# A change to a kernel

A Trainium2 kernel in raw Bass for eight cores. Each change is traced through the code before it is run; then its result is given, and at the end why.

## The inputs

From the reference program:

~~~python
kernel_name = 'mk_seq_preln_d1_jaxref_r4_0e1c33'
~~~

The reference program's inputs, by name, type and shape, before any split over the cores:

~~~text
L0_attn_x: float32 [4, 2048, 256]
L0_attn_Wq: float32 [256, 256]
L0_attn_Wm: float32 [256, 256]
L0_attn_W1: float32 [256, 512]
L0_attn_W2: float32 [512, 256]
L0_attn_g1: float32 [256]
L0_attn_b1: float32 [256]
L0_attn_g2: float32 [256]
L0_attn_b2: float32 [256]
L0_ffn_sim_matrix: float32 [256, 8]
L0_ffn_gates: float32 [8]
L0_ffn_q_proj: float32 [8, 256, 128]
L0_ffn_k_proj: float32 [8, 256, 128]
L0_ffn_v_proj: float32 [8, 256, 128]
L0_ffn_o_proj: float32 [8, 128, 256]
~~~

## The kernel

This version passes the check below. Parts that the changes do not touch are left out, as marked.

~~~python
from contextlib import ExitStack
import numpy as np
import concourse.bass as bass
from concourse import mybir
ALU = mybir.AluOpType
ACT = mybir.ActivationFunctionType
F32 = mybir.dt.float32
F32R = mybir.dt.float32r
AX_X = mybir.AxisListType.X
P = 128
TILES = 4
BLOCK = P * TILES
# ... lines 13 to 18 left out
ALL = LENGTH // P
# ... lines 20 to 22 left out
PAIR = PAIR_TILES * P
# ... lines 24 to 33 left out
        self.sem, self.per = sem, per
    def at(self, n, k=None):
        return max(0, n * self.per + (self.per if k is None else k))
class Tally:
    def __init__(self, sem, counts):
        self.sem, self.counts = sem, counts
    def at(self, n, k=None):
        if n < 0:
            return 0
        return max(0, sum(self.counts[:n]) + (self.counts[n] if k is None else k))
# ... lines 44 to 69 left out
def stage1(nc, t, sems):
# ... lines 71 to 73 left out
    ident, ones = t["ident"], t["ones"]
# ... lines 75 to 78 left out
    with ExitStack() as st:
# ... lines 80 to 120 left out
        xT_in = [[c.sem(f"xT_in{b}_{h}") for h in range(2)] for b in range(NB)]
# ... lines 122 to 165 left out
        fold_lo = c.sem("fold_lo")
# ... lines 167 to 201 left out
        def gpsimd(pool):
            pool.memset(ones[:, :], 1.0).then_inc(ones_set, 1)
# ... lines 204 to 271 left out
        def vector(dve):
# ... lines 273 to 292 left out
            def features(b, bank):
                dve.wait_ge(exp_ready.sem, exp_ready.at(b, bank + 1))
                first = b * TILES + 2 * bank
                dve.scalar_tensor_tensor(out=by_half(feat[:, first:first + 2, :]), in0=values(b, 2 * bank), scalar=0.0,
# ... lines 297 to 343 left out
            dve.tensor_tensor(g_lo[:, :, :], misc[1][:, :].rearrange("p (h n) -> p h n", h=2), g_hi[:, :, :].bitcast(F32),
                              ALU.subtract).then_inc(fold_lo, 1)
            for half in range(2):
                dve.wait_ge(fold_hi, 2 + half)
                dve.tensor_tensor(gw_lo[:, half, :], gw_bank(half), gw_hi[:, half, :].bitcast(F32),
                                  ALU.subtract).then_inc(fold_lo, 1)
# ... lines 350 to 430 left out
        def tensor(pe):
# ... lines 432 to 453 left out
            def sim_norms():
                pe.wait_ge(sim_squared, 1)
                pe.wait_ge(wq_split, 1)
                for half in range(2):
                    last = pe.matmul(misc[0][:, 0:E], ones[:, :], simsq[:, half, :], start=(half == 0), stop=(half == 1))
# ... lines 459 to 469 left out
                    pe.wait_ge(wm_in, 16)
                    for nh in range(2):
                        for half in range(2):
                            last = pe.transpose(misc[1][:, nh * C + half * P:nh * C + (half + 1) * P],
                                                wm[:, half, nh * P:(nh + 1) * P], ident[:, :])
                else:
                    half = b - 1
                    pe.wait_ge(ww_copied, b)
                    pe.wait_ge(w1_in, 16)
                    for nh in range(2):
                        last = pe.matmul(misc[1][:, :], wmT[:, nh, half * P:(half + 1) * P], w1[:, nh, :],
                                         start=(nh == 0), stop=(nh == 1))
                last.then_inc(ww_steps, 1)
            pe.wait_ge(ones_set, 1)
            pe.wait_ge(wq_in, 16)
            for half in range(2):
                last = pe.matmul(misc[0][:, 0:C], ones[:, :], wq_raw[:, half, :], start=(half == 0), stop=(half == 1))
            last.then_inc(wq_sum, 1)
            pe.wait_ge(wq_split, 3)
            project_q(0)
            sim_norms()
            fold_weights(0)
            project_q(1)
            values_keys(0)
            fold_weights(1)
            project_q(2)
            values_keys(1)
            fold_weights(2)
            turn_features()
            project_q(3)
            values_keys(2)
            values_keys(3)
            pe.wait_ge(ks_steps, 3)
            pe.wait_ge(featT_copied, 1)
            for half in range(2):
                out = den_bank[:, half, :]
                pe.matmul(out, ones[0:1, :], epsrow[:, 0:FIRST * P], start=True, stop=False)
                last = pe.matmul(out, kshead[:, half, :], featT[:, half, :], start=False, stop=True)
            last.then_inc(den_done, 1)
            pe.wait_ge(kv_masked, 1)
            for half in range(2):
                last = pe.transpose(kvT_bank[:, half, :], kv[:, half, :], ident[:, :])
            last.then_inc(kv_turned, 1)
            pe.wait_ge(ks_steps, 5)
            for half in range(2):
                last = pe.matmul(misc[0][:, half * P:(half + 1) * P], ones[:, :], ksdiag[:, half, :], start=True, stop=True)
            last.then_inc(ks_bcast, 1)
            pe.wait_ge(kvT_copied, 1)
            pe.wait_ge(ww_copied, 3)
            for half in range(2):
                last = pe.matmul(misc[1][:, half * C:(half + 1) * C], kvT[:, half, :], wm[:, half, :], start=True, stop=True)
            last.then_inc(g_done, 1)
            pe.wait_ge(q_copied.sem, q_copied.at(NB - 1))
            for half in range(2):
                pe.matmul(gw_bank(half), kvT[:, half, :], ww[:, half, :], start=True, stop=True).then_inc(gw_done, 1)
# ... lines 525 to 531 stand in the diff
PE_PLAN = """expert:0 hidden+2:0 hidden+2:1 expert:1 expert:2 qk_transpose-1 expert:3 expert:4 expert:5 message+2 mlp+2:0
    h2_transpose+1 expert:6 expert:7 mlp+2:1 expert:8 gate+1 expert:9 gate_transpose+1 expert:10 expert:11
    f_transpose+3 expert:12 expert:13 expert:14 expert:15"""
PE_END = """expert:0 hidden+2:0 expert:1 expert:2 hidden+2:1 expert:3 attend:4 attend:0 message+2 qk_transpose-1 attend:5
    attend:1 expert:4 expert:5 expert:6 attend:6 mlp+2:0 mlp+2:1 h2_transpose+1 expert:7 expert:8 expert:9
    gate+1 expert:10 attend:7 gate_transpose+1 attend:8 attend:2 expert:11 expert:12 expert:13 expert:14
    expert:15 attend:3 f_transpose+3"""
DVE_START = """stats:0:0 den+1:0 stats:0:1 den+1:1 aggr:0 den+1:2 hidden_low:0 hidden_low:1 f_low+1 stats:1:0 stats:1:1 aggr:1
    centre:0 centre:1 add:0 stats:2:0 add:1 stats:2:1 aggr:2 low_weights+3 low_weights+4 stats+1:0:0 stats+1:0:1
    aggr+1:0 hidden_low+1:0 den+2:0 h2_low logits hidden_low+1:1 router:0 router:1 router:2 den+2:1 den+2:2
    router:3 router:4 router:5 router:6 combine:2 combine:3 stats+1:1:0 stats+1:1:1 aggr+1:1 combine:4 combine:5
    low_weights+5 centre+1:0 centre+1:1 f_low+2 add+1:0 add+1:1 stats+1:2:0 stats+1:2:1 aggr+1:2 low_weights+6
    low_weights+7 hidden_low+2:0 hidden_low+2:1 den+3:0 den+3:1 stats+2:0:0 stats+2:0:1 den+3:2 aggr+2:0
    h2_low+1 stats+2:1:0 stats+2:1:1 combine:6 combine:7 combine:8 combine:9 aggr+2:1 logits+1 centre+2:0
    centre+2:1 combine:10 combine:11 router+1:0 add+2:0 router+1:1 combine:12 f_low+3 add+2:1 stats+2:2:0
    stats+2:2:1 aggr+2:2 router+1:2 router+1:3 combine:13 router+1:4 combine:14 router+1:5 router+1:6 combine:15"""
DVE_PLAN = """combine:2 combine:3 qk_low-1 hidden_low+2:0 hidden_low+2:1 den+3:0 den+3:1 stats+2:0:0 combine:4 stats+2:0:1
    den+3:2 aggr+2:0 combine:5 combine:6 h2_low+1 stats+2:1:0 stats+2:1:1 combine:7 combine:8 aggr+2:1 combine:9
    logits+1 centre+2:0 centre+2:1 combine:10 combine:11 router+1:0 add+2:0 router+1:1 combine:12 f_low+3
    add+2:1 stats+2:2:0 stats+2:2:1 router+1:2 aggr+2:2 router+1:3 combine:13 router+1:4 combine:14 router+1:5
    router+1:6 combine:15"""
DVE_END = """attend:4 combine:2 attend:0 combine:3 hidden_low+2:0 qk_low-1 combine:4 den+3:0 hidden_low+2:1 stats+2:0:0
    stats+2:0:1 den+3:1 den+3:2 aggr+2:0 attend:5 combine:5 attend:1 h2_low+1 combine:6 combine:7 centre+2:0
    stats+2:1:0 combine:8 combine:9 logits+1 aggr+2:1 attend:6 attend:7 stats+2:1:1 centre+2:1 combine:10
    combine:11 attend:8 router+1:0 attend:2 add+2:0 router+1:1 f_low+3 add+2:1 stats+2:2:0 stats+2:2:1
    combine:12 aggr+2:2 router+1:2 router+1:3 combine:13 combine:14 combine:15 attend:3 router+1:4 router+1:5
    router+1:6"""
ACT_START = """hidden_high:0 hidden_high:1 normalise_message f_high+1 high_weights+3 high_weights+4 normalise_x1
    hidden_high+1:0 h2_high gate_copy hidden_high+1:1 normalise_message+1 gate_exp begin:0 begin:1
    high_weights+5 f_high+2 high_weights+6 high_weights+7 base+3 normalise_x1+1 hidden_high+2:0 hidden_high+2:1
    h2_high+1 normalise_message+2 gate_copy+1 f_high+3 gate_exp+1 base+4 normalise_x1+2"""
ACT_PLAN = """begin:0 begin:1 hidden_high+2:0 v_high-1:0 qk_high-1 hidden_high+2:1 h2_high+1 normalise_message+2 v_high-1:1
    base+4 gate_copy+1 f_high+3 gate_exp+1 normalise_x1+2"""
ACT_END = """begin:0 begin:1 v_high-1:0 hidden_high+2:0 qk_high-1 h2_high+1 normalise_message+2 v_high-1:1 attend:0 f_high+3
    gate_copy+1 attend:1 attend:2 gate_exp+1 attend:3 attend:4 attend:5 normalise_x1+2 hidden_high+2:1 attend:6
    attend:7 attend:8"""
POOL_START = """ksum_product+1 residual scale_features+1 message_norm residual+1 add_message rstds:1 x1_normal x1_norm
    ksum_product+2 message_norm+1 add_message+1 scale_features+2 residual+2 routing residual+3 rstds+1:1
    x1_normal+1 x1_norm+1 ksum_product+3 message_norm+2 scale_features+3 add_message+2 rstds+2:1 residual+4
    x1_normal+2 x1_norm+2 routing+1"""
POOL_PLAN = """ksum_product+3 message_norm+2 scale_features+3 add_message+2 v_low-1:0 rstds+2:1 v_low-1:1 residual+4
    x1_normal+2 routing+1 x1_norm+2"""
POOL_END = """x1_normal+2 residual+4 rstds+2:1 scale_features+3 ksum_product+3 v_low-1:0 message_norm+2 v_low-1:1 routing+1
    x1_norm+2 add_message+2"""
def plan(text):
    steps = []
    for word in text.split():
        name, *parts = word.split(":")
        for sign in "+-":
            if sign in name:
                name, ahead = name.split(sign)
                break
        else:
            ahead = "0"
        steps.append((name, int(sign + ahead), [int(i) for i in parts]))
    return steps
def stage2(nc, t, sems):
# ... lines 589 to 593 left out
    BLOCKS = ALL // N
# ... lines 595 to 597 left out
    COVERS = range(BLOCKS + 1)
    first = t["first"]
    with ExitStack() as st:
# ... lines 601 to 635 left out
        X = [c.ps(f"X{i}", [P, BLOCK]) for i in range(4)]
        h2T_bank, lgT_bank, lg_bank = F[1][:, :], F[1][0:2 * E, 0:W], F[1][:, W:W + N * E]
        k_bank, q_bank = F[2][:, 0:W], F[2][:, W:W + W // 2]
        def banks(b):
            return X if b == 1 else F
# ... lines 641 to 707 left out
        qk_hi_ready = c.flag("qk_hi_ready", 2)
# ... lines 709 to 713 left out
        def real(b):
            return 0 <= b < BLOCKS
# ... lines 716 to 724 left out
        def run(b, text, steps):
            for name, ahead, parts in plan(text):
                if real(b + ahead):
                    steps[name](b + ahead, *parts)
# ... lines 729 to 735 left out
        def gpsimd(pool):
            def ksum_product(b):
                if b == 1:
                    pool.wait_ge(first["ks_copied"], 1)
                    pool.wait_ge(first["f_lo"], 1)
# ... lines 741 to 748 left out
            def residual(b):
                if b == 0:
                    pool.wait_ge(first["tables"], 5)
# ... lines 752 to 754 left out
            def rstds(b, n):
                steps = rstd_steps[n]
# ... lines 757 to 759 left out
                pool.tensor_scalar(ve[:, n, :], mv[:, n, :, 1], LN_EPS, None, ALU.add).then_inc(steps.sem, 1)
                pool.wait_ge(steps.sem, steps.at(b, 1))
                pool.tensor_tensor(rstd[:, n, :], ve[:, n, :], t["minus_half"][:, 0:N], ALU.pow).then_inc(steps.sem, 1)
# ... lines 763 to 818 left out
            steps = dict(ksum_product=ksum_product, scale_features=scale_features, residual=residual, rstds=rstds,
                 message_norm=message_norm, add_message=add_message, x1_normal=x1_normal, x1_norm=x1_norm,
                 routing=routing, v_low=v_low)
            run(0, POOL_START, steps)
            for b in COVERS[1:]:
                run(b, POOL_END if b >= END else POOL_PLAN, steps)
        def scalar(act):
# ... lines 826 to 828 left out
            def attend(b, k):
                if early(b, k):
# ... lines 831 to 833 left out
                    act.wait_ge(fz_ready.sem, fz_ready.at(BLOCKS - 2))
# ... lines 835 to 856 left out
            def base(b):
                act.wait_ge(first["base_steps"].sem, first["base_steps"].at(b * N // TILES))
# ... lines 859 to 871 left out
            def begin(b, i):
# ... lines 873 to 878 left out
                act.activation(acc[:, b % 2, i, 0:w], X[i][:, 0:w], ACT.Copy, scale=mask[:, b % 2, i, 0:1]).then_inc(begun.sem, 1)
# ... lines 880 to 882 left out
            def qk_high(b):
                act.wait_ge(qk_transposed.sem, qk_transposed.at(b))
                act.activation(kT_hi[:, cols_of(b)], k_bank, ACT.Copy).then_inc(qk_hi_ready.sem, 1)
                act.activation(qT_hi[:, own(b)], q_bank, ACT.Copy).then_inc(qk_hi_ready.sem, 1)
            steps = dict(attend=attend, high_weights=high_weights, base=base, f_high=f_high, hidden_high=hidden_high, normalise_message=normalise_message,
                 normalise_x1=normalise_x1, h2_high=h2_high, gate_copy=gate_copy, gate_exp=gate_exp,
                 begin=begin, v_high=v_high, qk_high=qk_high)
            run(0, ACT_START, steps)
            for b in COVERS[1:]:
                run(b, ACT_END if b >= END else ACT_PLAN, steps)
        def vector(dve):
# ... lines 894 to 898 left out
            def attend(b, k):
# ... lines 900 to 969 left out
                dve.tensor_tensor(lg[:, :, :], lg_bank.rearrange("p (t n) -> p t n", t=N),
                                  rnorm[:, :].unsqueeze(2).to_broadcast([P, N, E]), ALU.mult).then_inc(lg_ready.sem, 1)
            def router(b, step):
                p = b % 2
                def per_tile(a):
                    return a.unsqueeze(2).to_broadcast([P, N, E])
                def pairs(a):
                    return a.rearrange("p t e j -> p t (e j)")
                def order(a):
                    return a[:, :, :].rearrange("p e j -> p (e j)").unsqueeze(1).to_broadcast([P, N, E * E])
                lj = logit[:, :, :].unsqueeze(2).to_broadcast([P, N, E, E])
                le = logit[:, :, :].unsqueeze(3).to_broadcast([P, N, E, E])
                if step == 0:
                    dve.wait_ge(lg_ready.sem, lg_ready.at(b))
                    dve.tensor_tensor(logit[:, :, :], lg[:, :, :], t["sig"][:, :].unsqueeze(1).to_broadcast([P, N, E]),
                                      ALU.subtract).then_inc(gate_steps.sem, 1)
                if step == 1:
                    dve.wait_ge(gate_steps.sem, gate_steps.at(b, 1))
                    dve.tensor_tensor(above[:, :, :, :], lj, le, ALU.is_gt).then_inc(pair_steps.sem, 1)
                    dve.tensor_tensor(atleast[:, :, :, :], lj, le, ALU.is_ge).then_inc(pair_steps.sem, 1)
                    dve.tensor_reduce(top[:, 0, :], logit[:, :, :], AX_X, ALU.max).then_inc(top_steps.sem, 1)
                if step == 2:
                    dve.wait_ge(pair_steps.sem, pair_steps.at(b, 2))
                    dve.tensor_tensor(pairs(atleast), pairs(atleast), order(t["before"]), ALU.mult).then_inc(pair_steps.sem, 1)
                    dve.tensor_tensor(pairs(above), pairs(above), order(t["notbefore"]), ALU.mult).then_inc(pair_steps.sem, 1)
                    dve.wait_ge(top_steps.sem, top_steps.at(b, 1))
                    dve.tensor_scalar(top[:, 1, :], top[:, 0, :], 0.0, None, ALU.is_le).then_inc(top_steps.sem, 1)
                    dve.tensor_scalar(top[:, 2, :], top[:, 0, :], 0.0, None, ALU.max).then_inc(top_steps.sem, 1)
                if step == 3:
                    dve.wait_ge(pair_steps.sem, pair_steps.at(b, 4))
                    dve.tensor_tensor(pairs(above), pairs(above), pairs(atleast), ALU.add).then_inc(pair_steps.sem, 1)
                if step == 4:
                    dve.wait_ge(pair_steps.sem, pair_steps.at(b, 5))
                    dve.tensor_reduce(rank[:, :, :], above[:, :, :, :], AX_X, ALU.add).then_inc(gate_steps.sem, 1)
                    dve.wait_ge(route_ready.sem, route_ready.at(b - 1))
                    dve.wait_ge(top_steps.sem, top_steps.at(b, 3))
                    dve.scalar_tensor_tensor(out=gated[:, :, :], in0=logit[:, :, :], scalar=0.0, in1=per_tile(top[:, 2, :]),
                                             op0=ALU.max, op1=ALU.subtract).then_inc(expo_in.sem, 1)
                if step == 5:
                    dve.wait_ge(gate_steps.sem, gate_steps.at(b, 2))
                    dve.scalar_tensor_tensor(out=fallback[:, :, :], in0=rank[:, :, :], scalar=2.0,
                                             in1=per_tile(top[:, 1, :]), op0=ALU.is_lt, op1=ALU.mult).then_inc(gate_steps.sem, 1)
                if step == 6:
                    dve.wait_ge(gate_steps.sem, gate_steps.at(b, 3))
                    dve.scalar_tensor_tensor(out=mask[:, p, :, :], in0=logit[:, :, :], scalar=0.0, in1=fallback[:, :, :],
                                             op0=ALU.is_gt, op1=ALU.max).then_inc(mask_ready.sem, 1)
            def combine(b, k):
                i, e = tile_expert(k)
                w = width(i)
                dve.wait_ge(expert_done.sem, expert_done.at(b, k + 1))
                if e == 1:
                    dve.wait_ge(begun.sem, begun.at(b, i + 1))
                else:
                    dve.wait_ge(combined.sem, combined.at(b, k - 2 * N + 1))
# ... lines 1024 to 1032 stand in the diff
                 hidden_low=hidden_low, h2_low=h2_low, logits=logits, router=router, combine=combine,
                 qk_low=qk_low)
            run(0, DVE_START, steps)
            for b in COVERS[1:]:
                run(b, DVE_END if b >= END else DVE_PLAN, steps)
        def tensor(pe):
            def split(hi, lo, *at):
                return hi[(slice(None), *at)], lo[(slice(None), *at)]
            def f_transpose(b):
                pe.wait_ge(fz_ready.sem, fz_ready.at(b - 1))
                pe.wait_ge(h_lo.sem, h_lo.at(before(b), 1) if b > 1 else 0)
                for half in range(2):
                    for i in range(N):
                        last = pe.transpose(fT_bank(b)[:, half * W + i * P:half * W + (i + 1) * P],
                                            fz[:, i, half * P:(half + 1) * P], ident[:, :])
                last.then_inc(f_transposed.sem, 1)
            def message(b):
                if b == 0:
                    pe.wait_ge(first["fold_lo"], 3)
                    pe.wait_ge(first["f_lo"], 1)
                pe.wait_ge(f_lo.sem, f_lo.at(b - 1))
                pe.wait_ge(msg_normal.sem, msg_normal.at(b - 1))
                pe.wait_ge(qk_lo_ready.sem, qk_lo_ready.at(b - 3))
                for i in range(N):
                    cols = slice(i * P, (i + 1) * P)
                    last = product(pe, msg_bank(b, i),
                                   [(split(*fT(b), hf, cols), split(t["g_hi"], t["g_lo"], hf)) for hf in range(2)])
                last.then_inc(msg_done.sem, 1)
            def hidden(b, s):
                if s == 0:
                    pe.wait_ge(f_lo.sem, f_lo.at(b - 1))
                else:
                    pe.wait_ge(lg_ready.sem, lg_ready.at(b - 2))
                for k in (2 * s, 2 * s + 1):
                    cols = slice(k * P, (k + 1) * P)
                    last = product(pe, hidden_bank(b, s)[:, k % 2 * W:(k % 2 + 1) * W],
                                   [(split(t["gw_hi"], t["gw_lo"], hf, cols), split(*fT(b), hf)) for hf in range(2)])
                last.then_inc(hid_done.sem, 1)
            def mlp(b, i):
                if b == 0:
                    pe.wait_ge(first["w2_split"], 2)
                pe.wait_ge(h_lo.sem, h_lo.at(b))
                pe.wait_ge(u_ready.sem, u_ready.at(b - 1))
                cols = slice(i * P, (i + 1) * P)
                last = product(pe, mlp_bank(b, i), [(split(*hid(b), k, cols), split(t["w2_hi"], t["w2_lo"], k)) for k in range(4)])
                if i == N - 1:
                    last.then_inc(mlp_done.sem, 1)
            def h2_transpose(b):
                pe.wait_ge(h_lo.sem, h_lo.at(min(b + 1, BLOCKS - 1) if b else 0))
                pe.wait_ge(lg_ready.sem, lg_ready.at(b - 1))
                pe.wait_ge(h2_ready.sem, h2_ready.at(b))
                for half in range(2):
                    for i in range(N):
# ... lines 1086 to 1096 stand in the diff
                pe.wait_ge(h2_lo.sem, h2_lo.at(b))
                for hf in range(2):
                    pe.matmul(lgT_bank, t["sn"][:, hf, :], h2T_lo[:, b % 2, hf, :], start=(hf == 0), stop=False)
                    last = pe.matmul(lgT_bank, t["sn"][:, hf, :], h2T_hi[:, b % 2, hf, :], start=False, stop=(hf == 1))
                last.then_inc(lgT_done.sem, 1)
            def gate_transpose(b):
                if b == 0:
                    pe.wait_ge(first["tables"], 1)
                pe.wait_ge(lgT_copied.sem, lgT_copied.at(b))
                for i in range(N):
                    last = pe.matmul(lg_bank[:, i * E:(i + 1) * E], lgT[:, i * P:(i + 1) * P], t["stack"][0:2 * E, :], start=True, stop=True)
                last.then_inc(lg_done.sem, 1)
            def expert(b, k):
                i, e = tile_expert(k)
                w = width(i)
                if b == 0 and i == 0:
                    pe.wait_ge(t["w_split"], e + 1)
                if b == 0 and k == 2:
                    pe.wait_ge(first["ks_copied"], 1)
                if b == 0 and k < 2:
                    pe.wait_ge(h_lo.sem, h_lo.at(1, k + 1))
                if 4 <= k < 4 + N:
                    pe.wait_ge(begun.sem, begun.at(b, k - 4 + 1))
                else:
                    pe.wait_ge(combined.sem, combined.at(b, k - 4 - N + 1 if k >= 4 else k - 4 + 1))
                cols = slice(i * P, (i + 1) * P)
                pairs = []
                for hf in range(2):
                    at = slice((e * 2 + hf) * W3, (e * 2 + hf) * W3 + w)
                    pairs.append((split(h2T_hi, h2T_lo, b % 2, hf, cols), (t["w_hi"][:, at], t["w_lo"][:, at])))
                product(pe, X[k % 4][:, 0:w], pairs).then_inc(expert_done.sem, 1)
            def attend(b, k):
                if early(b, k):
                    slot, ch, bank = early(b, k)
                    w = chunk_width(slot, ch)
                    place = banks_of_chunks[k]
                    if place in banks_of_chunks[:k]:
                        pe.wait_ge(exp_done.sem, exp_done.at(max(i for i in range(k) if banks_of_chunks[i] == place)))
                    else:
                        taken = {0: h_lo, 1: lg_ready, 3: u_ready}[place]
                        pe.wait_ge(taken.sem, taken.at(BLOCKS - 1))
                    pe.wait_ge(qk_lo_ready.sem, qk_lo_ready.at(slot))
                    cols = slice(slot * P, (slot + 1) * P)
                    keys = slice(ch * BLOCK, ch * BLOCK + w)
                    product(pe, bank[:, 0:w], [((qT_hi[:, cols], qT_lo[:, cols]), (kT_hi[:, keys], kT_lo[:, keys]))])\
                        .then_inc(s_done.sem, 1)
            def qk_transpose(b):
                pe.wait_ge(msg_normal.sem, msg_normal.at(min(b + 2, BLOCKS - 1)))
                pe.wait_ge(combined.sem, combined.at(b))
# ... lines 1146 to 1160 stand in the diff
    out:1:2 exp:10 out:1:3 out:1:4 turn:1:0 turn:1:1 turn:1:2 out:1:5 out:1:6 turn:1:3 value:1:0 value:1:1
    sums:1 turn:1:4 turn:1:5 value:1:2 value:1:3 turn:1:6 turn:1:7 value:1:4 out:1:7 turn:1:8 value:1:5
    value:1:6 turn:1:9 value:1:7 turn:1:10 turn:1:11 value:1:8 value:1:9 turn:1:12 turn:1:13 keep:1 value:1:10
    value:1:11 turn:1:14 value:1:12 value:1:13 turn:1:15 out:2:0 out:2:1 value:1:14 out:2:2 value:1:15 out:2:3
    out:2:4 keep:2 out:2:5 out:2:6 out:2:7 out:3:0 out:3:1 out:3:2 out:3:3 out:3:4 out:3:5 out:3:6 out:3:7"""
def slot_chunks(slot):
    return [(slot, ch) for ch in reversed(range((slot + 2) // 2))]
def chunk_width(slot, ch):
    return min(BLOCK, (slot + 1) * PAIR - ch * BLOCK)
def slot_columns(slot):
    return PAIR * (slot + 1)
def stage3(nc, t, sems):
    x1, route, ident, bias = t["x1"], t["route"], t["ident"], t["bias"]
    kT_hi, kT_lo, v_hi, v_lo, qT_hi, qT_lo = (t[n] for n in ("kT_hi", "kT_lo", "v_hi", "v_lo", "qT_hi", "qT_lo"))
    wo_raw, csum = t["wo_raw"], t["csum"]
    second = t["second"]
    LAST = second["blocks"] - 1
    GROUPS = SLOTS // TILES
    SEEN = [2 * TILES * (j + 1) for j in range(GROUPS)]
    PAIRS = SLOTS // 2
    STEPS = 2 * E * C // BLOCK
    LATE = range(EARLY_SLOTS, SLOTS)
    CHUNKS = [chunk for s in LATE for chunk in slot_chunks(s)]
    BY_VECTOR = (0, 2, 4, 6, 7)
    BY_POOL = (1, 3, 5)
    with ExitStack() as st:
        c = Ctx(nc, st, "c_", sems)
        wo_hi = c.sb("wo_hi", [P, E * C], F32R)
        wo_lo = c.sb("wo_lo", [P, E * C], F32R)
        weight = c.sb("weight", [P, SLOTS, E])
        late_probs = c.sb("probs", [P, sum(slot_columns(s) for s in LATE)])
        cmax = c.sb("cmax", [P, SLOTS, NB])
        tmax = c.sb("tmax", [P, SLOTS])
        nmax = c.sb("nmax", [P, SLOTS])
        rsum = c.sb("rsum", [P, 2, SLOTS])
        pT_hi = c.sb("pT_hi", [P, 3, BLOCK], F32R)
        pT_lo = c.sb("pT_lo", [P, 3, BLOCK], F32R)
        oT_hi = c.sb("oT_hi", [P, GROUPS, BLOCK], F32R)
        oT_lo = c.sb("oT_lo", [P, GROUPS, BLOCK], F32R)
        term = c.sb("term", [P, 2, 6, C])
        S = [c.ps(f"S{i}", [P, BLOCK]) for i in range(4)]
        T = [c.ps(f"T{i}", [P, BLOCK]) for i in range(3)]
        Y = c.ps("Y", [P, BLOCK])
        s_done = c.flag("s_done", 1)
        causal_done = c.flag("causal_done", 1)
        cmax_ready = c.flag("cmax_ready", 1)
        tmax_ready = c.flag("tmax_ready", 1)
        nmax_ready = c.flag("nmax_ready", 1)
        exp_done = c.flag("exp_done", 1)
        p_transposed = c.flag("p_transposed", 1)
        p_hi = c.flag("p_hi", 1)
        p_lo = c.flag("p_lo", 1)
        pv_done = c.flag("pv_done", 1)
        wo_high = c.flag("wo_high", 1)
        wo_low = c.flag("wo_low", 1)
# ... lines 1216 to 1225 left out
        def probs(s):
            if s < EARLY_SLOTS:
                return t["early_probs"](s)
            first = sum(slot_columns(k) for k in LATE if k < s)
            return late_probs[:, first:first + slot_columns(s)]
# ... lines 1231 to 1239 left out
        def own_tiles(a, j):
            first = own_tile(j * TILES)
            return a[:, first:first + 2 * TILES, :].rearrange("p (s two) n -> p s two n", two=2)[:, :, 0, :]
# ... lines 1243 to 1267 left out
        def run(steps):
            for name, _, parts in plan(ATTEND):
                if name in steps:
                    steps[name](*parts)
        def sync(sp):
            for p in range(PAIRS):
                sp.wait_ge(summed.sem, summed.at(p))
                first = own_tile(2 * p)
                own = x1[:, first:first + 4, :].rearrange("p (s two) c -> p s two c", two=2)[:, :, 0, :]
                sp.dma_start(t["out"][:, 2 * p:2 * p + 2, :], own).then_inc(stored, 16)
            sp.wait_ge(stored, 16 * PAIRS)
        def gpsimd(pool):
# ... lines 1280 to 1286 left out
            def split(q):
# ... lines 1288 to 1298 left out
            run(dict(split=split, sums=weights, out=out))
        def scalar(act):
            def split(q):
                part = quarter(q)
                if q == 0:
                    act.wait_ge(second["expert_done"].sem, second["expert_done"].at(LAST))
                act.wait_ge(t["wo_in"], 16)
                act.activation(wo_hi[:, part], wo_raw[:, part], ACT.Copy).then_inc(wo_high.sem, 1)
            def exp(k):
                s, ch, w, lead, _ = chunk(k)
# ... lines 1309 to 1312 left out
            def turn(j, u):
# ... lines 1314 to 1321 left out
            def out(p, r):
                if r in BY_POOL:
                    s, g = 2 * p + r % 2, r // 2
                    act.wait_ge(out_done.sem, out_done.at(p, r + 1))
                    act.wait_ge(weight_ready.sem, weight_ready.at(p // 2))
                    act.wait_ge(added.sem, added.at(p - 2))
                    for e in range(2):
                        act.activation(term[:, p % 2, 2 * BY_POOL.index(r) + e, :], out_bank(p, r)[:, e * C:(e + 1) * C], ACT.Copy,
                                       scale=weight[:, s, 2 * g + e:2 * g + e + 1]).then_inc(scaled.sem, 1)
            run(dict(split=split, exp=exp, turn=turn, keep=keep, out=out))
        def vector(dve):
            def score(k):
                s, ch, w, lead, last = chunk(k)
                n = LATE.index(s)
                dve.wait_ge(s_done.sem, s_done.at(k))
                if lead:
                    pair = S[k % 4][:, w - PAIR:w]
                    dve.tensor_tensor(pair, pair, bias[:, :], ALU.add).then_inc(causal_done.sem, 1)
                    dve.wait_ge(causal_done.sem, causal_done.at(n))
                dve.tensor_reduce(cmax[:, s, ch:ch + 1], S[k % 4][:, 0:w], AX_X, ALU.max).then_inc(cmax_ready.sem, 1)
                if last:
                    dve.wait_ge(cmax_ready.sem, cmax_ready.at(k))
                    dve.tensor_reduce(tmax[:, s:s + 1], cmax[:, s, 0:len(slot_chunks(s))], AX_X, ALU.max).then_inc(tmax_ready.sem, 1)
                    dve.wait_ge(tmax_ready.sem, tmax_ready.at(n))
                    dve.tensor_scalar(nmax[:, s:s + 1], tmax[:, s:s + 1], -SCALE, None, ALU.mult).then_inc(nmax_ready.sem, 1)
            def sums(j):
                if j > 0:
                    dve.wait_ge(exp_done.sem, exp_done.at(len(CHUNKS) - 1))
                slots = slice(j * TILES, (j + 1) * TILES)
                dve.tensor_reduce(rsum[:, 0, slots], csum[:, slots, :], AX_X, ALU.add).then_inc(rsum_ready.sem, 1)
            def turn(j, u):
                n, lo = nth(j, u), seeing(j, u) * P
                dve.wait_ge(p_hi.sem, p_hi.at(n))
                dve.tensor_tensor(pT_lo[:, n % 3, lo:], T[n % 3][:, lo:], pT_hi[:, n % 3, lo:].bitcast(F32),
                                  ALU.subtract).then_inc(p_lo.sem, 1)
            def keep(h):
                j, cols, bank = kept(h)
                dve.wait_ge(o_hi.sem, o_hi.at(h))
                dve.tensor_tensor(oT_lo[:, j, cols], bank, oT_hi[:, j, cols].bitcast(F32), ALU.subtract).then_inc(o_lo.sem, 1)
            def out(p, r):
                if r in BY_VECTOR:
                    s, g = 2 * p + r % 2, r // 2
                    dve.wait_ge(out_done.sem, out_done.at(p, r + 1))
                    dve.wait_ge(weight_ready.sem, weight_ready.at(p // 2))
                    if r % 2:
                        dve.wait_ge(added.sem, added.at(p))
                    acc = x1[:, own_tile(s), :]
                    for e in range(2):
                        dve.wait_ge(summed.sem, summed.at(p, 2 * BY_VECTOR.index(r) + e))
                        dve.scalar_tensor_tensor(out=acc, in0=out_bank(p, r)[:, e * C:(e + 1) * C],
                                                 scalar=weight[:, s, 2 * g + e:2 * g + e + 1],
                                                 in1=acc, op0=ALU.mult, op1=ALU.add).then_inc(summed.sem, 1)
            run(dict(score=score, sums=sums, turn=turn, keep=keep, out=out))
        def tensor(pe):
            def score(k):
# ... lines 1377 to 1382 stand in the diff
                keys = slice(ch * BLOCK, ch * BLOCK + w)
                product(pe, S[k % 4][:, 0:w], [((qT_hi[:, cols], qT_lo[:, cols]), (kT_hi[:, keys], kT_lo[:, keys]))])\
                    .then_inc(s_done.sem, 1)
            def turn(j, u):
                n = nth(j, u)
                if n == 0:
                    pe.wait_ge(second["combined"].sem, second["combined"].at(LAST))
                pe.wait_ge(p_lo.sem, p_lo.at(n - 3))
                if j > 0:
                    pe.wait_ge(exp_done.sem, exp_done.at(len(CHUNKS) - 1))
                    if u < 3:
                        pe.wait_ge(*reader(1, u))
                for i in range(seeing(j, u), TILES):
                    last = pe.transpose(T[n % 3][:, i * P:(i + 1) * P], probs(j * TILES + i)[:, u * P:(u + 1) * P], ident[:, :])
                last.then_inc(p_transposed.sem, 1)
            def value(j, u):
                n, lo = nth(j, u), seeing(j, u) * P
                if n == 0:
                    pe.wait_ge(second["v_lo_ready"].sem, second["v_lo_ready"].at(LAST))
                pe.wait_ge(p_lo.sem, p_lo.at(n))
                if j == 0:
                    places = [(Y, slice(lo, BLOCK), SEEN[0] - 1)]
                else:
                    half = BLOCK // 2
                    places = [(Y, slice(lo, half), SEEN[1] - 5), (S[3], slice(max(lo, half), BLOCK), SEEN[1] - 1)]
                    if u == 0:
                        pe.wait_ge(*reader(1, 3))
                for bank, cols, end in places:
                    if u <= end:
                        last = product(pe, bank[:, cols], [((v_hi[:, u, :], v_lo[:, u, :]), (pT_hi[:, n % 3, cols], pT_lo[:, n % 3, cols]))],
                                       begin=(u == 0), end=(u == end))
                last.then_inc(pv_done.sem, 1)
            def out(p, r):
                s, g = 2 * p + r % 2, r // 2
                pe.wait_ge(o_lo.sem, o_lo.at(max(0, p - 1)))
                pe.wait_ge(wo_low.sem, wo_low.at(g))
                before = out_before(p, r)
                if before:
                    pe.wait_ge(*reader(*before))
                if out_bank(p, r) in S:
                    pe.wait_ge(exp_done.sem, exp_done.at(len(CHUNKS) - 1))
                if p == 3 and out_bank(p, r) in T:
                    pe.wait_ge(p_lo.sem, p_lo.at(nth(1, SEEN[1] - 1)))
                w = slice(g * BLOCK, (g + 1) * BLOCK)
# ... lines 1427 to 1433 stand in the diff
    "Wq": [P, 2, C], "Wm": [P, 2, C], "W1": [P, 2, 2 * C], "W2": [P, 4, C], "sim": [P, 2, E], "gates": [E],
    "g1": [C], "b1": [C], "g2": [C], "b2": [C], "Wkvq": [P, 2 * E * W3], "Wo": [P, E * C],
}
def build():
    nc = bass.Bass("TRN2", target_bir_lowering=False)
    t = {name: nc.dram_tensor(name, shape, F32, kind="ExternalInput").ap() for name, shape in INPUTS.items()}
    t["out"] = nc.dram_tensor("out", [P, SLOTS, C], F32, kind="ExternalOutput").ap()
    with ExitStack() as st, ExitStack() as sems:
        c = Ctx(nc, st, "")
        t["x1"] = c.sb("x1", [P, ALL, C])
        t["route"] = c.sb("route", [P, ALL, E])
        t["ident"] = c.sb("ident", [P, P])
        t["minus_one"] = c.sb("minus_one", [P, E])
        for name, shape in (("kT", [P, LENGTH]), ("v", [P, ALL, D]), ("qT", [P, LENGTH // 2])):
            for part in ("_hi", "_lo"):
                t[name + part] = c.sb(name + part, shape, F32R)
        t["feat"] = c.sb("feat", [P, ALL, C])
        t["wo_raw"] = c.sb("wo_raw", [P, E * C])
        t["wo_in"] = c.sem("wo_in")
        t["bias"] = c.sb("bias", [P, PAIR])
        t["csum"] = c.sb("csum", [P, SLOTS, NB])
        t["bias_in"] = c.sem("bias_in")
        def early_probs(s):
            first = PAIR * s * (s + 1) // 2
            return t["feat"][:, :, :].rearrange("p t n -> p (t n)")[:, first:first + slot_columns(s)]
        t["early_probs"] = early_probs
        with ExitStack() as until_attention:
            c = Ctx(nc, until_attention, "")
            t["ones"] = c.sb("ones", [P, P])
            for name in ("rstd", "grow", "shift"):
                t[name] = c.sb(name, [P, ALL])
            t["based"] = c.flag("based", PAIR_TILES)
            t["ksum"] = c.sb("ksum", [P, C])
            t["minus_half"] = c.sb("minus_half", [P, E])
            t["half"] = c.sb("half", [P, E])
            t["stack"] = c.sb("stack", [P, E])
            t["sn"] = c.sb("sn", [P, 2, 2 * E], F32R)
            t["sig"] = c.sb("sig", [P, E])
            for name, shape in (("g1b", [P, C]), ("g2b", [P, C]), ("b12", [P, C]), ("before", [P, E, E]), ("notbefore", [P, E, E])):
                t[name] = c.sb(name, shape)
            for name, shape in (("fT", [P, 2, PAIR_TILES * P]), ("w2", [P, 4, C]), ("w", [P, 2 * E * W3]), ("g", [P, 2, C]), ("gw", [P, 2, 2 * C])):
                for part in ("_hi", "_lo"):
                    t[name + part] = c.sb(name + part, shape, F32R)
            t["w_raw"] = c.sb("w_raw", [P, RAW, 2 * W3])
            t["raw_in"] = [c.flag(f"raw_in{i}", 16) for i in range(RAW)]
            t["w_high"], t["w_split"] = c.sem("w_high"), c.sem("w_split")
            stages = [stage1(nc, t, sems), stage2(nc, t, sems)]
        stages.append(stage3(nc, t, sems))
        with nc.Block() as block:
            @block.sync
            def _(sp):
                for stage in stages:
                    stage["sync"](sp)
            @block.gpsimd
            def _(pool):
# ... lines 1489 to 1491 left out
            def _(dve):
# ... lines 1493 to 1495 left out
            def _(act):
# ... lines 1497 to 1499 left out
            def _(pe):
# ... lines 1501 to 1503 left out
def kernel(L0_attn_x, L0_attn_Wq, L0_attn_Wm, L0_attn_W1, L0_attn_W2, L0_attn_g1, L0_attn_b1, L0_attn_g2, L0_attn_b2,
# ... lines 1505 to 1519 left out
    for core in range(CORES):
        b, turn = divmod(core, 2)
        pairs = np.stack([x[b, :, turn], x[b, :, 1 - turn]], axis=1).reshape(ALL, P, C)
        pair_bias = np.full((P, P), 0.0 if turn else MASKED, np.float32)
# ... lines 1524 to 1527 left out
    for core in range(CORES):
        out[core // 2, :, core % 2] = r.results[core]["out"].transpose(1, 0, 2)
    return out.reshape(BATCH, LENGTH, C)
~~~

## The check

Each version is built for the chip and then run in the instruction-level simulator with its race detector on. The run must end, and the outputs must be finite and agree with the reference within bounds. A version can fail by a data race, a semaphore race, a deadlock, NaN or inf, wrong values, a read of memory that it has not written, or a refusal by the build. The simulator fills memory that was never written with NaN and refuses most reads of bytes that still belong to an earlier tile.

## Change 1, to the kernel above

~~~diff
--- before.py
+++ after.py
@@ -525,7 +525,7 @@
         t["first"] = dict(ks_copied=ks_copied, fold_lo=fold_lo, f_lo=f_lo, w2_split=w2_split, gate_dve=gate_dve,
                           gate_pool=gate_pool, tables=tables, base_steps=base_steps, kvT_copied=kvT_copied)
         return dict(sync=sync, gpsimd=gpsimd, vector=vector, scalar=scalar, tensor=tensor)
-PE_START = """message hidden:0 hidden:1 f_transpose+1 mlp:0 mlp:1 message+1 hidden+1:0 warm:26 h2_transpose hidden+1:1 gate
+PE_START = """message hidden:0 hidden:1 f_transpose+1 mlp:0 mlp:1 message+1 hidden+1:0 h2_transpose hidden+1:1 gate
     gate_transpose expert:0 expert:1 expert:2 expert:3 mlp+1:0 mlp+1:1 expert:4 expert:5 f_transpose+2 expert:6
     expert:7 hidden+2:0 expert:8 hidden+2:1 message+2 mlp+2:0 h2_transpose+1 mlp+2:1 gate+1 expert:9 expert:10
     gate_transpose+1 expert:11 f_transpose+3 expert:12 expert:13 expert:14 expert:15"""
@@ -1024,9 +1024,10 @@
                 dve.scalar_tensor_tensor(out=acc[:, b % 2, i, 0:w], in0=X[k % 4][:, 0:w], scalar=mask[:, b % 2, i, e:e + 1],
                                          in1=acc[:, b % 2, i, 0:w], op0=ALU.mult, op1=ALU.add).then_inc(combined.sem, 1)
             def qk_low(b):
-                dve.wait_ge(qk_hi_ready.sem, qk_hi_ready.at(b))
+                dve.wait_ge(qk_hi_ready.sem, qk_hi_ready.at(b, 1))
                 dve.tensor_tensor(kT_lo[:, cols_of(b)], k_bank, kT_hi[:, cols_of(b)].bitcast(F32),
                                   ALU.subtract).then_inc(qk_lo_ready.sem, 1)
+                dve.wait_ge(qk_hi_ready.sem, qk_hi_ready.at(b))
                 dve.tensor_tensor(qT_lo[:, own(b)], q_bank, qT_hi[:, own(b)].bitcast(F32),
                                   ALU.subtract).then_inc(qk_lo_ready.sem, 1)
             steps = dict(attend=attend, low_weights=low_weights, den=den, f_low=f_low, stats=stats, aggr=aggr, centre=centre, add=add,
@@ -1086,11 +1087,6 @@
                         last = pe.transpose(h2T_bank[:, half * W + i * P:half * W + (i + 1) * P],
                                             u[:, b % 2, i, half * P:(half + 1) * P], ident[:, :])
                 last.then_inc(h2_transposed.sem, 1)
-            def warm(b, n):
-                if b == 0:
-                    pe.wait_ge(first["fold_lo"], 1)
-                for _ in range(n):
-                    pe.matmul(X[3][:, 0:P], t["ones"][:, :], t["ones"][:, :], start=True, stop=True)
             def gate(b):
                 if b == 0:
                     pe.wait_ge(first["gate_dve"], 5)
@@ -1146,15 +1142,16 @@
                 for i in range(N):
                     last = pe.transpose(k_bank[:, i * P:(i + 1) * P], acc[:, b % 2, i, 0:D], ident[:, :])
                 pe.transpose(q_bank, acc[:, b % 2, 0, KV:W3], ident[:, :]).then_inc(qk_transposed.sem, 1)
-            steps = dict(attend=attend, warm=warm, f_transpose=f_transpose, message=message, hidden=hidden, mlp=mlp, h2_transpose=h2_transpose, gate=gate,
+            steps = dict(attend=attend, f_transpose=f_transpose, message=message, hidden=hidden, mlp=mlp, h2_transpose=h2_transpose, gate=gate,
                  gate_transpose=gate_transpose, expert=expert, qk_transpose=qk_transpose)
             run(0, PE_START, steps)
-            for b in COVERS[1:]:
+            for b in range(1, BLOCKS):
                 run(b, PE_END if b >= END else PE_PLAN, steps)
+            t["last_turn"] = qk_transpose
         t["second"] = dict(expert_done=expert_done, combined=combined, qk_lo_ready=qk_lo_ready, v_lo_ready=v_lo_ready,
                            exp_done=exp_done, early_chunks=len(chunks), blocks=BLOCKS)
         return dict(sync=sync, gpsimd=gpsimd, vector=vector, scalar=scalar, tensor=tensor)
-ATTEND = """score:0 split:0 turn:0:0 score:1 score:2 turn:0:1 split:1 turn:0:2 exp:0 value:0:0 score:3 split:2 turn:0:3
+ATTEND = """score:0 score:1 last_turn split:0 turn:0:0 score:2 turn:0:1 split:1 turn:0:2 exp:0 value:0:0 score:3 split:2 turn:0:3
     exp:1 turn:0:4 sums:0 score:4 exp:2 value:0:1 value:0:2 turn:0:5 value:0:3 turn:0:6 score:5 split:3 turn:0:7
     value:0:4 score:6 value:0:5 value:0:6 value:0:7 keep:0 exp:3 exp:4 score:7 out:0:0 exp:5 out:0:1 out:0:2
     out:0:3 score:8 exp:6 score:9 out:0:4 score:10 out:0:5 out:0:6 out:0:7 out:1:0 exp:7 exp:8 exp:9 out:1:1
@@ -1377,6 +1374,7 @@
                 s, ch, w, _, _ = chunk(k)
                 if k == 0:
                     pe.wait_ge(second["exp_done"].sem, second["exp_done"].at(second["early_chunks"] - 1))
+                if k == 2:
                     pe.wait_ge(second["qk_lo_ready"].sem, second["qk_lo_ready"].at(LAST))
                 pe.wait_ge(exp_done.sem, exp_done.at(k - 4))
                 cols = slice(s * P, (s + 1) * P)
@@ -1427,7 +1425,9 @@
                 j, cols = s // TILES, slice(s % TILES * P, (s % TILES + 1) * P)
                 product(pe, out_bank(p, r)[:, :], [((oT_hi[:, j, cols], oT_lo[:, j, cols]), (wo_hi[:, w], wo_lo[:, w]))])\
                     .then_inc(out_done.sem, 1)
-            run(dict(score=score, turn=turn, value=value, out=out))
+            def last_turn():
+                t["last_turn"](LAST)
+            run(dict(score=score, last_turn=last_turn, turn=turn, value=value, out=out))
         return dict(sync=sync, gpsimd=gpsimd, vector=vector, scalar=scalar, tensor=tensor)
 INPUTS = {
     "x_in": [P, ALL, C], "xT_in": [P, NB, 2, BLOCK], "pair_bias": [P, P],
~~~

### Trace

1. The hunks, in order.
 - `PE_START`: the word `warm:26` goes; it wrote bank X[3].
 - `qk_low`: the first wait drops from `at(b)` to `at(b, 1)`; the full wait moves between the two subtracts. Touches `qk_hi_ready`, `k_bank`, `q_bank`, `kT_lo`, `qT_lo`.
 - `def warm` is removed, with its wait on `first["fold_lo"]` at 1.
 - Stage 2 tensor: `steps` loses `warm`; the loop `COVERS[1:]` becomes `range(1, BLOCKS)`; `t["last_turn"] = qk_transpose`.
 - `ATTEND`: `score:0 split:0 turn:0:0 score:1 score:2` becomes `score:0 score:1 last_turn split:0 turn:0:0 score:2`.
 - Stage 3 `score`: the wait on `qk_lo_ready.at(LAST)` moves from k == 0 to k == 2.
 - Stage 3 tensor: `last_turn()` calls `t["last_turn"](LAST)`.

2. Removal of `warm`. It wrote X[3][:, 0:P] with start and stop both true and incremented nothing, so no count changes. Its wait was `fold_lo` >= 1. `message` at b == 0 comes first in `PE_START` and waits `fold_lo` >= 3, which is stronger and earlier on the same queue. Expert 3, the first real user of X[3], waits on `combined.at(b, 0)`, which is at most 0 for b = 0; its ordering against stage 1 readers rests on `ks_copied` at k == 2 and others, none of which came from `warm`. Its matmul begins its own group. Closed by the `fold_lo` >= 3 wait.

3. `qk_low`. `qk_hi_ready = c.flag("qk_hi_ready", 2)`, so per = 2. `at(b, 1)` = 2b + 1, `at(b)` = 2b + 2. ACT's `qk_high` increments after kT_hi, then after qT_hi. The first subtract reads kT_hi and k_bank: value 2b + 1 proves the kT_hi write finished, as increments fire on completion and ScalarE's queue is strict FIFO.
 Does a PSUM clash arise? k_bank is F[2][:, 0:W] and q_bank F[2][:, W:W + W // 2], the same bank. While DVE reads k_bank for the first subtract at 2b + 1, ACT may be reading q_bank for its second activation. The Trainium skill's PSUM page says two engines on the same bank and quadrant at once raise `PSUM_COLLISION`, reads against reads included, disjoint columns of the bank too.
 Previously `at(b)` forced both ACT reads to finish before either DVE read began. Now DVE's first read of F[2] and ACT's second read of F[2] have no order.

4. Is F[2] one bank? W is N*P; h2T_bank is F[1][:, :], holding two halves of W columns, as `half * W + i * P` shows. With N = 2 (mlp i in 0 and 1, k_bank filled by i in range(N), 16 experts as N*8), W = 256 and F[2] has 512 fp32 columns, 2 KiB, one bank. k_bank is columns 0:256, q_bank 256:384. Both operands span 128 partitions, so all four quadrants coincide.
 Does any line order them? ACT's second activation waits on nothing from DVE; it issues right after the first. DVE's subtract waits only for the first activation's increment. So the two reads overlap in ordinary execution: a 256-column kT copy finishes, then the 128-column qT copy runs while DVE starts.
 Whether the simulator's detector counts two reads of one bank is the question. Neither access writes PSUM, and a data race in the memory sense needs a write. The Trainium skill calls it a hardware error, and choice B names a bank conflict, yet whether the check reports read against read is not shown.

5. Does the passing code ever read one bank from two engines with nothing between? In stage 3 `out`, ACT handles r in (1, 3, 5) and DVE the others, each reading `out_bank(p, r)`, and PE waits for the `reader` of `out_before(p, r)` before it writes a bank again. In `turn`, DVE waits `p_hi.at(n)`, after ACT's only read. In stage 1, `fold_lo` reads misc[1] and then `gw_bank(half)` under `fold_hi` >= 2 + half: at half = 0, DVE reads gw_bank(0) while ACT may be making gw_hi for half 1. `gw_bank`'s definition is left out, so whether those share a bank is unknown; ww fills 2*C = 512 columns per half, which is a whole bank each, so they differ. In `hidden`, each s has one bank with one increment visible. The printed code thus keeps readers of one bank apart, as far as it shows.

6. The moved final transpose. Old order at b = BLOCKS: `run(BLOCKS, PE_END)` ran only words whose b + ahead is real; with ahead -1 that is `qk_transpose-1` alone, plus `attend:k`, whose ahead is 0 and fails `real(BLOCKS)`. So the dropped trip held exactly qk_transpose(LAST), now made in `last_turn`. Other engines still run `COVERS[1:]`, so ACT's qk_high(LAST) and DVE's qk_low(LAST) sit before their stage 3 work.
 Could this deadlock? PE now does score:0 and score:1 first. score:0 waits `exp_done` of the early chunks, made by ACT in attend of b < BLOCKS, before b = BLOCKS. It waits `exp_done.at(-4)`, which is 0. Neither needs DVE's stage 3. Then `last_turn` waits msg_normal, made by ACT, and `combined.at(LAST)`, made by DVE before its qk_low(LAST). No cycle.

7. Banks: stage 3's S0 to S3, T0 to T2, Y reuse PSUM after stage 2's F and X. F are presumably one group of four and X the other; c_ order against them depends on left-out allocation lines. score:0 writes S[0], score:1 writes S[1]; k_bank sits in F[2]. If S maps to F, S[0] and S[1] are F[0] and F[1], and score:2 on S[2] = F[2] waits for `qk_lo_ready.at(LAST)`, after both reads. That fits the move to k == 2. F[0], F[1] and F[3] were used by early attends (`{0: h_lo, 1: lg_ready, 3: u_ready}`), covered by the exp_done wait. ACT's exp is the last reader there, after DVE's.

8. Data for score:0 and score:1. CHUNKS starts at slot EARLY_SLOTS, highest chunk first. Each reads kT and qT columns. Slot s is made by block s (`own(b)`, one P per block). There are eight slots (TILES 4, out pairs to 3) and BLOCKS = 8. Early slots end before LATE; ATTEND's score:10 as the highest visible shows LATE starts about slot 3 or 4: early attends run 0 to 8, nine chunks being 1+1+2+2+3 for slots 0 to 4, so EARLY_SLOTS is 5. Slot 5 has chunks 2, 1, 0 and needs keys to (5 + 1)*256 = 1536, from blocks 0 to 5. score:0, score:1 and score:2 are slot 5; LAST = 7.
 Are `qk_lo` of block 5 awaited? PE's message(7) waits `qk_lo_ready.at(7 - 3)`, block 4. The early `attend` waits `at(slot)` up to 4. But qk_low(6) runs in DVE trip 7; exp_done for the early chunks at trip 7 needs ACT's attend:8, which follows PE's attend:8 in program. DVE's trip-6 qk_low(5) comes before DVE's trip-7 attends, and ACT's exps need the maxima DVE makes there. Provided END is 6 (`early` hidden), block 5 is complete. This closes on ordering through DVE's queue, with its lines partly left out.

9. Weighing. The relocated transpose, the moved wait and the removed `warm` close on counts and queue order. The one exposed access is DVE's `k_bank` read beside ACT's `q_bank` read in F[2], unordered in all eight blocks. The Trainium skill states that this collides even read on read. Every trip meets it, so the forecast is a PSUM bank conflict, with doubt only over whether the check reports read pairs.

Verdict before the run: it fails with a data race (chance of passing: 36 in 100).

### Result

The version failed with a data race.

~~~text
PsumBankConflict: PSUM bank conflict (core 0): DVE READ(b_F2) and the earlier Activation READ(b_F2) both use PSUM bank 2, partitions 0-31, and nothing orders them: the earlier instruction is Activation instruction #96 and engine DVE is only synchronized with Activation instructions through #95.
Prior Instruction I-2378 : ACT Activation out=[dt.float32r@qT_hi_set:[[1024, 128], [1, 128]]] in=[dt.float32@b_F2_set+256:[[512, 128], [1, 128]], 0, 1, 0] func=ActivationFunctionType.Copy  update:S[b_qk_hi_ready]++1
Current Instruction I-1175 : DVE TensorTensor out=[dt.float32r@kT_lo_set:[[2048, 128], [1, 256]]] in=[dt.float32@b_F2_set:[[512, 128], [1, 256]], dt.float32@kT_hi_set:[[2048, 128], [1, 256]]] op=AluOpType.subtract  update:S[b_qk_lo_ready]++1
~~~

## Trying a fix

Steps 3 and 4 found this: DVE's `kT_lo` subtract reads bank 2 (`b_F2`) after `at(b, 1)`, while Activation #96 reads `q_bank`; DVE is synchronized only through #95. The first subtract must wait for both `qk_high` reads, so `at(b)` belongs before it.

~~~diff
--- before.py
+++ after.py
@@ -1025,8 +1025,7 @@
                                          in1=acc[:, b % 2, i, 0:w], op0=ALU.mult, op1=ALU.add).then_inc(combined.sem, 1)
             def qk_low(b):
-                dve.wait_ge(qk_hi_ready.sem, qk_hi_ready.at(b, 1))
+                dve.wait_ge(qk_hi_ready.sem, qk_hi_ready.at(b))
                 dve.tensor_tensor(kT_lo[:, cols_of(b)], k_bank, kT_hi[:, cols_of(b)].bitcast(F32),
                                   ALU.subtract).then_inc(qk_lo_ready.sem, 1)
-                dve.wait_ge(qk_hi_ready.sem, qk_hi_ready.at(b))
                 dve.tensor_tensor(qT_lo[:, own(b)], q_bank, qT_hi[:, own(b)].bitcast(F32),
                                   ALU.subtract).then_inc(qk_lo_ready.sem, 1)
~~~

With 2b + 2 awaited first, both ACT reads of F[2] end before either DVE read. No count or space total changes. The moved last transpose and the removed `warm` stay as they were. The remaining risk is a second fault hidden so far: `score:0` and `score:1` now read block 5's keys and queries, and write S[0] and S[1], on the `exp_done` wait alone. That ordering runs through DVE's queue and likely holds. Chance of passing: 84 in 100.

The patched version passed the check.

The run confirms that ending both ScalarE reads of bank 2 before the first VectorE read is enough here; the patched version was not run on a chip. The patch cures the fault and adds no more order than that. It gives up the early start of the `kT_lo` subtract. The forecast's "on the `exp_done` wait alone" is too narrow for block 5's keys and queries: PE's `qk_transpose(6)`, ahead of `score:0` on the same queue, waits for `combined.at(6)`, and both `DVE_PLAN` and `DVE_END` place `qk_low-1`, here block 5, before `combine:15` of block 6. That the writes to S[0] and S[1] are safe still rests on left-out lines, and no run tested the moved transpose and wait alone.

## Why change 1 failed

The deciding rule is on the Trainium skill's PSUM page: two engines must not access one bank and quadrant at once, reads included. The page reports ScalarE reads against VectorE reads, disjoint columns too, raising `PSUM_COLLISION` and mostly returning wrong data, so overlap on a chip does harm. Before the change, `qk_hi_ready.at(b)` ahead of the first subtract kept the two engines apart.

The trace in hindsight. Step 3 decided it and step 4 placed both slices in one bank. The result settles step 4's doubt, since read against read is reported.

Step 6 stands in "held exactly qk_transpose(LAST)": `PE_END` and `PE_PLAN` hold no other -1 word, and `attend`, with ahead 0, fails `real(BLOCKS)`. Step 5 stands in keeping the two halves of `gw_bank` apart: `gw` is declared `[P, 2, 2 * C]`, so each half fills 512 fp32 columns, one whole bank, although the definition of `gw_bank` is left out.

Step 8 is false in "LATE starts about slot 3 or 4": `score:0` to `score:10` are eleven chunks, which slots 5, 6 and 7 supply as 3 + 4 + 4, so LATE starts at slot 5, as the same step then finds from the nine early attends. Step 4's "choice B" refers to nothing printed here and supports nothing. Steps 7 and 8 guessed at hidden lines: the stage 3 bank mapping and `END`. The patched version keeps the moved transpose and the moved wait and passes, so the simulator accepts them together, which does not prove those guesses.

To carry over. When a wait is loosened so one engine starts after the first of another engine's two PSUM reads, check whether the second read lies in the same bank and quadrant: read against read, even on different columns, still needs an order.
